# A change to a kernel

A Trainium2 kernel in raw Bass. Each change is traced through the code before it is run; then its result is given, and at the end why.

## The inputs

From the reference program:

~~~python
kernel_name = 'mk_pixart_seq_d2_seqx_r2_0ed7fa'
~~~

The reference program's inputs, by name, type and shape:

~~~text
x: float32 [8, 224, 512]
cond_1024: float32 [8, 512]
ctx_1024: float32 [8, 750, 512]
L0_xcond_ln1_w: float32 [1024, 512]
L0_xcond_ln1_b: float32 [1024]
L0_xcond_ln2_w: float32 [1024, 512]
L0_xcond_ln2_b: float32 [1024]
L0_xcond_ln3_w: float32 [1024, 512]
L0_xcond_ln3_b: float32 [1024]
L0_xcond_qkv_w: float32 [1536, 512]
L0_xcond_sa_out_w: float32 [512, 512]
L0_xcond_q_w: float32 [512, 512]
L0_xcond_k_w: float32 [512, 512]
L0_xcond_v_w: float32 [512, 512]
L0_xcond_ca_out_w: float32 [512, 512]
L0_xcond_ffn_w1: float32 [2048, 512]
L0_xcond_ffn_b1: float32 [2048]
L0_xcond_ffn_w2: float32 [512, 2048]
L0_xcond_ffn_b2: float32 [512]
L1_xcond_W_mod: float32 [512, 3072]
L1_xcond_b_mod: float32 [3072]
L1_xcond_W_qkv: float32 [512, 1536]
L1_xcond_b_qkv: float32 [1536]
L1_xcond_W_proj: float32 [512, 512]
L1_xcond_b_proj: float32 [512]
L1_xcond_W_qc: float32 [512, 512]
L1_xcond_b_qc: float32 [512]
L1_xcond_W_kvc: float32 [512, 1024]
L1_xcond_b_kvc: float32 [1024]
L1_xcond_W_cproj: float32 [512, 512]
L1_xcond_b_cproj: float32 [512]
L1_xcond_W_mlp1: float32 [512, 2048]
L1_xcond_b_mlp1: float32 [2048]
L1_xcond_W_mlp2: float32 [2048, 512]
L1_xcond_b_mlp2: float32 [512]
~~~

## The kernel

This version passes the check below. Parts that the changes do not touch are left out, as marked.

~~~python
from contextlib import ExitStack
import numpy as np
import concourse.bass as bass
from concourse import mybir
F32 = mybir.dt.float32
F32R = mybir.dt.float32r
BF16 = mybir.dt.bfloat16
ALU = mybir.AluOpType
ACT = mybir.ActivationFunctionType
AX = mybir.AxisListType
B, N, D = 8, 224, 512
NC = 750
H, HD = 16, 32
FF = 2048
P = 128
KT = D // P
TT, TP = 2, 112
HG = P // HD
NG = H // HG
SCALE = HD ** -0.5
# ... lines 21 to 26 stand in the diff
    def __init__(self, sem):
        self.sem, self.base, self.per = sem, CREDIT, 0
    def at(self, rnd, n):
        rnd, ahead = rnd if isinstance(rnd, tuple) else (rnd, 0)
        return rnd * self.per + (self.base + ahead * self.per + n)
class Signals:
    def __init__(self, nc, ctx):
        def new(name):
            self.all[name] = Tally(ctx.enter_context(nc.semaphore(name)))
            return self.all[name]
        self.all = {}
        self.const = new("const")
        self.c_in = new("c_in")
        self.c_silu = new("c_silu")
        self.m_raw0 = new("m_raw0")
        self.m_raw1 = new("m_raw1")
        self.tr_full = new("tr_full")
# ... lines 44 to 51 stand in the diff
        self.res_in = new("res_in")
        self.ctx_in = new("ctx_in")
        self.gate_in = new("gate_in")
        self.fill0 = new("fill0")
        self.fill1 = new("fill1")
        self.x_out = new("x_out")
        self.two_waits = new("two_waits")
        self.stats = new("stats")
        self.ln_var = new("ln_var")
        self.rstd = new("rstd")
        self.xn_ready = new("xn_ready")
# ... lines 63 to 70 left out
        self.y_full, self.y_free = new("y_full"), new("y_free")
        self.xm_ready = new("xm_ready")
        self.xm_hi = new("xm_hi")
        self.xm_lo = new("xm_lo")
# ... lines 75 to 96 left out
        self.up_full = new("up_full")
        self.g_flat = new("g_flat")
        self.g_hi = new("g_hi")
        self.g_lo = new("g_lo")
        self.down_done = new("down_done")
        self.y_mid = new("y_mid")
        self.y_gate = new("y_gate")
        self.y_ready = new("y_ready")
    def plan(self, **per):
        for tally in self.all.values():
            tally.per = 0
        for name, n in per.items():
            self.all[name].per = n
    def close(self, once, rounds):
# ... lines 111 to 145 stand in the diff
        wv = w.rearrange("(k p) n -> p k n", p=P)
        chunks += [wv[:, :, c:c + D] for c in range(0, w.shape[1], D)]
    NV = len(chunks)
    with ExitStack() as ctx:
        def sb(name, shape, dt=F32):
            return ctx.enter_context(nc.sbuf_tensor(name, shape, dt))
        raw = sb("mod_raw", [P, 2, KT, D])
        cond = sb("cond", [P, 2, KT, B])
        rows = sb("mod_rows_sb", [B, NV, D])
        bias = sb("mod_bias", [B, NV, D])
        ps_rows = ctx.enter_context(nc.psum_tensor("ps_rows", [B, 2, D], F32))
        ps_vec = ctx.enter_context(nc.psum_tensor("ps_vec", [P, NV, KT, B], F32))
        s.plan(m_raw0=16 * NV // 2, m_raw1=16 * NV // 2, c_in=32 + 16 * 4, tr_full=NV, tr_free=NV, mod_rows=1,
             const=CONSTS, c_silu=1, gates_out=32)
# ... lines 160 to 217 left out
CONSTS = 8
# ... lines 219 to 231 left out
def ln_vector_stats(dve, s, rnd, x, st, mv, tiles, pad, stats, var):
    for i in range(tiles):
        dve.bn_stats(st[:, i, :], x[:, i, :]).then_inc(stats.sem, 1)
    dve.wait_ge(stats.sem, stats.at(rnd, tiles))
    dve.tensor_copy(pad[:, 0:1], pad[:, 1:2])
    for i in range(tiles):
        dve.bn_aggr(mv[:, i, :], st[:, i, :]).then_inc(var.sem, 1)
def ln_pool_rstd(pool, s, rnd, mv, rs, eps, nh, tiles, var, rstd):
    pool.wait_ge(var.sem, var.at(rnd, tiles))
    pool.wait_ge(rstd.sem, rstd.at(rnd, 0))
    pool.tensor_tensor(rs[:, 0, :], mv[:, :, 1], eps, ALU.add).then_inc(rstd.sem, 1)
    pool.wait_ge(rstd.sem, rstd.at(rnd, 1))
    pool.tensor_tensor(rs[:, 1, :], rs[:, 0, :], nh, ALU.pow).then_inc(rstd.sem, 1)
def ln_vector_apply(dve, s, rnd, x, mv, rs, tiles, rstd, ready):
    dve.wait_ge(rstd.sem, rstd.at(rnd, 2))
    for i in range(tiles):
        dve.tensor_scalar(x[:, i, :], x[:, i, :], mv[:, i, 0:1], rs[:, 1, i:i + 1],
                          ALU.subtract, ALU.mult).then_inc(ready.sem, 1)
class Attention:
    def __init__(self, cross, layer):
        self.cross, self.layer = cross, layer
        self.keys = NC if cross else N
        self.kp = 125 if cross else TP
        self.tiles = self.keys // self.kp
# ... lines 256 to 261 left out
        self.rope = layer == 0
# ... lines 263 to 266 left out
        before = [(db - 1, e) for db, e in [w for w in body if w[1][0] in self.per_kind][-2:]]
# ... lines 268 to 283 left out
    def f(self, g, u):
        return [("f", g, u, k) for k in range(KT)]
    def v(self, *tiles):
        return [("v", i, k) for i in tiles for k in range(KT)]
    def prepare(self):
        m = [("m", 0, u) for u in range(self.mu)]
        half = self.mu // 2
        out = [("cln",)] * self.cross + [("ctx", i) for i in range(8 if self.cross else 0)]
        out += [("ln",)] + [("x", i) for i in range(2)]
        def group(g):
            fs = [self.f(g, u) for u in range(self.fu)]
            hs = [[("h", g, u)] for u in range(self.fu)]
# ... lines 296 to 306 stand in the diff
        def weave(main, fill):
            out, n = [], 0
            for i, e in enumerate(main):
                out.append(e)
# ... lines 311 to 342 left out
        ctx = mark([("ctx", i) for i in range(8)], 1)
# ... lines 344 to 356 left out
def attention_phase(nc, s, t, io, cross, layer, x_src, x_dst):
    a = Attention(cross, layer)
    ln = 3 * layer + int(cross)
    biased = layer == 1
    pre = "c" if cross else "s"
    with ExitStack() as ctx:
        def sb(name, shape, dt=F32):
# ... lines 364 to 383 stand in the diff
        xm = sb("xm", [P, 2, N])
        xh, xl = sb("xh", [P, KT, N], F32R), sb("xl", [P, KT, N], F32R)
        if cross:
            craw = craw_all[0:125]
            cst, cmv, crs = sb("cst", [125, 6, 6]), sb("cmv", [125, 6, 2]), sb("crs", [125, 2, 6])
            ch, cl = sb("ch", [P, KT, NC], F32R), sb("cl", [P, KT, NC], F32R)
            src = sb("src", [P, 2, NC + N], F32R)
            stk = sb("stk", [P, 2, HG, NC + N], F32R)
        else:
            src = sb("src", [P, 2, 4, 2, N], F32R)
            st2 = sb("st2", [P, 2, 2, HG, 2, N], F32R)
        kvh, kvl = (ch, cl) if cross else (xh, xl)
        wid = 376 if cross else N
# ... lines 397 to 407 stand in the diff
            ym = sb("ym", [TP, D])
            bq, bk = sb("bq", [P, KT]), sb("bk", [P, KT])
            bv, bo = sb("bv", [P, D]), sb("bo", [P, D])
            gate = sb("gate", [TP, D]) if not cross else None
        wk = psum("wk", [P, 2, 512])
# ... lines 413 to 428 left out
        def sum_pair(eng, b, g, c):
# ... lines 430 to 432 left out
            if c == 0:
                eng.wait_ge(s.sum_done.sem, s.sum_done.at(b, g))
                eng.tensor_tensor(es[:], tile[0], tile[1], ALU.add).then_inc(s.e_sum.sem, 1)
            else:
                for k in range(2):
                    eng.wait_ge(s.e_sum.sem, s.e_sum.at(b, e_count(cs) + k))
                    eng.tensor_tensor(es[:], es[:], tile[k], ALU.add).then_inc(s.e_sum.sem, 1)
        def f_width(u):
            return a.kcols[u][1] - a.kcols[u][0] if u < len(a.kcols) else N
        def f_dst(g, u, half):
            isq = u == a.fu - 1
            if not cross:
                return src[:, g // 2, 2 * isq + half, g % 2, :]
# ... lines 446 to 456 stand in the diff
             s_full=NG * HG * a.pairs, s_free=NG * HG * a.pairs, shift_full=NG * 2, shift_free=NG * 2,
             av_done=NG * a.pairs, sum_done=NG, stats=TT, ln_var=TT, rstd=2, xn_ready=TT,
             cstats=6 * cn, cvar=6 * cn, crstd=2 * cn, cn_ready=6 * cn,
             xm_ready=KT // 2, xm_hi=KT, xm_lo=KT, cx_hi=8 * cross,
# ... lines 461 to 467 stand in the diff
        xv = x_src.rearrange("b (t p) d -> b p t d", p=TP)
# ... lines 469 to 491 stand in the diff
                if cross:
                    sp.wait_ge(s.ctx_full.sem, s.ctx_full.at(r, 0))
                    sp.dma_start(craw[:], io["ctx"][at].rearrange("(t p) d -> p t d", p=125)).then_inc(s.ctx_in.sem, 16)
            def refill(r, i):
                if cross:
# ... lines 497 to 501 left out
                    rows = [slice(HD * j, HD * (j + 1)) for j in range(HG)]
                    for j in range(HG):
                        sp.dma_start(f32(stk[0:HD, i % 2, j, 0:NC]), f32(src[rows[j], 1, 0:NC])).then_inc(sem, 16)
# ... lines 505 to 520 left out
            def batch(b, more):
                if more:
                    load((b, 1), b + 1)
                if gated:
                    sp.wait_ge(s.y_gate.sem, s.y_gate.at(b, 0))
                    sp.dma_start(gate[:], io["gates"][0, b].partition_broadcast(TP)).then_inc(s.gate_in.sem, 16)
                sp.wait_ge(s.x_out.sem, s.x_out.at(b, 0))
                sp.dma_start(res[:], xv[b]).then_inc(s.res_in.sem, 16)
# ... lines 529 to 531 left out
                if more:
                    refill((b, 1), 0)
                    refill((b, 1), 1)
# ... lines 535 to 540 stand in the diff
                batch(b, True)
            batch(B - 1, False)
# ... lines 543 to 549 stand in the diff
                    i = (g * a.pairs + c) * HG + j
                    if c == 0 and j in (0, 2):
                        pe.wait_ge(s.shift_free.sem, s.shift_free.at(r, 2 * g + j // 2 + 1))
                    pe.wait_ge(s.s_free.sem, s.s_free.at(r, i - 1))
                    for k in range(2):
                        kt = 2 * c + k
                        mm = pe.matmul(ps_s[0:a.kp, i % 2, k * N:(k + 1) * N],
                                       kstack(g, j, STACKM, kt * a.kp, (kt + 1) * a.kp),
                                       qstack(g, j, STACKM, 0, N), start=True, stop=True)
                    mm.then_inc(s.s_full.sem, 1)
# ... lines 560 to 593 left out
                def shifts(r, g, half):
                    pe.wait_ge(s.m_ready.sem, s.m_ready.at(r, 2 * g + half + 1))
                    pe.wait_ge(s.shift_free.sem, s.shift_free.at(r, 2 * g + half))
                    for j in (2 * half, 2 * half + 1):
                        for q in range(TT):
                            c0 = (j % 2) * N + q * TP
                            mm = pe.matmul(ps_shift[STACK:STACKM, c0:c0 + TP], mhl[:, j, q, :],
                                           t.ident_bf[0:TP, 0:TP], start=True, stop=True)
                    mm.then_inc(s.shift_full.sem, 1)
                for db, e, bank, user in events:
                    kind, r = e[0], (b, db)
                    if user is not None and (kind not in ("f", "v") or e[-1] == 0):
# ... lines 606 to 612 stand in the diff
                        for i in range(3):
                            mm = pe.transpose(to[:, i * 125:(i + 1) * 125], craw[:, 3 * half + i, k * P:(k + 1) * P],
                                              t.ident[0:125, 0:125])
                        mm.then_inc(s.ctx_full.sem, 1)
                    elif kind == "x":
                        if e[1] == 0:
                            pe.wait_ge(s.xn_ready.sem, s.xn_ready.at(r, TT))
                        for k in range(2):
                            for i in range(TT):
                                c0 = k * N + i * TP
                                kk = 2 * e[1] + k
                                mm = pe.transpose(to[:, c0:c0 + TP], xa[:, i, kk * P:(kk + 1) * P],
# ... lines 625 to 674 left out
                pe.wait_ge(free[e[0]].sem, free[e[0]].at(0, a.nth(e) + 1))
            with pe.Fori(0, B - 1) as b:
                batch(b, a.body)
# ... lines 678 to 695 stand in the diff
                    elif kind == "ln":
                        dve.wait_ge(s.x_in.sem, s.x_in.at(r, 16))
                        ln_vector_stats(dve, s, r, xa, stt[0:TP], mv[0:TP], TT, t.pad, s.stats, s.ln_var)
                        ln_vector_apply(dve, s, r, xa, mv[0:TP], rs[0:TP, :, 0:TT], TT, s.rstd, s.xn_ready)
                    elif kind == "ctx":
                        k, half = e[1] // 2, e[1] % 2
                        c = slice(375 * half, 375 * half + 375)
                        dve.wait_ge(s.cx_hi.sem, s.cx_hi.at(r, e[1] + 1))
                        dve.tensor_tensor(cl[:, k, c], fr[:, 0:375], f32(ch[:, k, c]), ALU.subtract).then_inc(s.ctx_free.sem, 1)
# ... lines 705 to 763 left out
                    elif kind == "y":
# ... lines 765 to 770 left out
                        if biased:
                            dve.wait_ge(s.y_free.sem, s.y_free.at(r, i))
                            dve.tensor_tensor(ym[:], y, bo[0:TP, :], ALU.add).then_inc(s.y_mid.sem, 1)
                            dve.wait_ge(s.y_mid.sem, s.y_mid.at(r, i + 1))
                            y = ym[:]
                            if gated:
                                dve.tensor_tensor(ym[:], ym[:], gate[:], ALU.mult).then_inc(s.y_gate.sem, 1)
                                dve.wait_ge(s.y_gate.sem, s.y_gate.at(r, i + 1))
                        dve.tensor_tensor(res[:, i, :], res[:, i, :], y, ALU.add).then_inc(s.y_free.sem, 1)
            batch(0, a.prologue)
            with dve.Fori(0, B - 1) as b:
                batch(b, a.body)
# ... lines 783 to 793 stand in the diff
                        if e[1] == 0:
                            act.wait_ge(s.f_full.sem, s.f_full.at(r, 0))
                            act.wait_ge(s.v_full.sem, s.v_full.at(r, 0))
                        act.activation(ch[:, k, c], wk[:, bank, 0:375], ACT.Copy).then_inc(s.cx_hi.sem, 1)
                    elif kind == "x":
                        for kk in range(2):
                            k = 2 * e[1] + kk
                            if kk == 0:
                                act.wait_ge(s.xm_ready.sem, s.xm_ready.at(r, e[1] + 1))
                            else:
                                act.wait_ge(s.x_free.sem, s.x_free.at(r, e[1] + 1))
                            act.activation(xh[:, k, :], xm[:, k % 2, :], ACT.Copy).then_inc(s.xm_hi.sem, 1)
# ... lines 806 to 835 left out
                    elif kind == "d":
                        g = e[1]
                        act.wait_ge(s.a_flat.sem, s.a_flat.at(r, g + 1))
                        act.activation(ah[:, g, :], af[:], ACT.Copy).then_inc(s.a_hi.sem, 1)
            batch(0, a.prologue)
            with act.Fori(0, B - 1) as b:
                batch(b, a.body)
# ... lines 843 to 848 stand in the diff
                    if kind == "cln" and biased:
                        ln_pool_rstd(pool, s, r, cmv, crs, t.eps[0:125, 1, 0:6], t.neghalf[0:125, 0:6], 6, s.cvar, s.crstd)
                    elif kind == "ln":
                        ln_pool_rstd(pool, s, r, mv[0:TP, 0:TT], rs[0:TP, :, 0:TT], t.eps[0:TP, layer, 0:TT],
                                     t.neghalf[0:TP, 0:TT], TT, s.ln_var, s.rstd)
                    elif kind == "x":
                        for kk in range(2):
                            k = 2 * e[1] + kk
                            pool.wait_ge(s.xm_hi.sem, s.xm_hi.at(r, k + 1))
                            pool.tensor_tensor(xl[:, k, :], xm[:, k % 2, :], f32(xh[:, k, :]), ALU.subtract).then_inc(s.xm_lo.sem, 1)
                    elif kind == "f" and a.rope and e[-1] == KT - 1:
                        _, g, u, _ = e
# ... lines 861 to 883 left out
def feed_forward(nc, s, t, io, layer, x_src, x_dst):
    ln = 3 * layer + 2
    PB = 2
    T4 = PB * TT
    M = PB * N
    FC = FF // P
    gated = layer == 1
    LAG = 2
    HS = 3
    with ExitStack() as ctx:
        def sb(name, shape, dt=F32):
# ... lines 895 to 902 stand in the diff
        xh, xl = sb("xh", [P, KT, M], F32R), sb("xl", [P, KT, M], F32R)
        hf = sb("hf", [P, 2, M])
        hh, hl = sb("hh", [P, HS, M], F32R), sb("hl", [P, HS, M], F32R)
        b1 = sb("b1_col", [P, FC])
        b2 = sb("b2_all", [TP, D])
        ym = sb("ym", [TP, D])
        gate = sb("gate", [TP, PB, D]) if gated else None
        ps_u = ctx.enter_context(nc.psum_tensor(f"f{layer}_u", [P, 3, 512], F32))
# ... lines 911 to 917 stand in the diff
        yv = x_dst.rearrange("(r b) (t p) d -> r p (b t) d", p=TP, b=PB)
# ... lines 919 to 930 stand in the diff
                        sp.dma_start(gate[:, i, :], io["gates"][1, PB * r + i].partition_broadcast(TP)).then_inc(s.gate_in.sem, 16)
                sp.wait_ge(s.x_out.sem, s.x_out.at(r, 0))
# ... lines 933 to 1030 stand in the diff
        def sb(name, shape, dt=F32):
            return ctx.enter_context(nc.sbuf_tensor(name, shape, dt))
        self.ident = sb("ident", [P, P])
        self.ident_bf = sb("ident_bf", [P, P], BF16)
        self.ones = sb("ones", [P, HD])
        self.neghalf = sb("neghalf", [P, 8])
        self.eps = sb("eps", [P, 2, 8])
        self.pad = sb("pad", [P, 2])
        self.mod = sb("mod", [P, 6, 2, KT, B])
# ... lines 1040 to 1050 left out
        for layer in range(2):
# ... lines 1052 to 1056 left out
    half = HD // 2
# ... lines 1058 to 1061 left out
def kernel(**inputs):
# ... lines 1063 to 1067 left out
    cos, sin = rope_tables()
# ... lines 1069 to 1085 left out
    io = {k: nc.dram_tensor(k, v.shape, F32, kind="ExternalInput").ap() for k, v in arrays.items()}
    io["out"] = nc.dram_tensor("out", (B, N, D), F32, kind="ExternalOutput").ap()
    for k in ("x1", "x2", "x3"):
        io[k] = nc.dram_tensor(k, (B, N, D), F32, kind="Internal").ap()
    io["gates"] = nc.dram_tensor("gates", (2, B, D), F32, kind="Internal").ap()
# ... lines 1091 to 1093 left out
~~~

## The check

Each version is built for the chip and then run in the instruction-level simulator with its race detector on. The run must end, and the outputs must be finite and agree with the reference within bounds. A version can fail by a data race, a semaphore race, a deadlock, NaN or inf, wrong values, a read of memory that it has not written, or a refusal by the build. The simulator fills memory that was never written with NaN and refuses most reads of bytes that still belong to an earlier tile. The race detector takes semaphore waits and drains, with what follows from them, as order. Queue order serves between TensorE's matmuls and transposes, except in the row-tile case below; on another engine it does not order a compute instruction's write after an earlier compute instruction's read, whatever the distance. It also counts as data races, when nothing orders them, two engines on one PSUM bank and 32-partition quadrant, reads included; two matmuls from different row tiles of one tiling mode into one bank and quadrant; and two Pool instructions in which different Q7 cores both read or both write the same 16 partitions, the cores being counted from each operand's start partition. A wait on an engine's compute instruction covers its earlier compute instructions. Most reads of SBUF or PSUM bytes last written under another tensor's name are refused, padding included.

## Change 1, to the kernel above

~~~diff
--- before.py
+++ after.py
@@ -21,6 +21,7 @@
 STACK = 3 * HD
 STACKM = STACK + 2
 CHUNK = 1024
+SLOTS = 6
 SWAP = [(i + HD // 2) % HD for i in range(HD)]
 CREDIT = 16
 class Tally:
@@ -44,8 +45,7 @@
         self.tr_free = new("tr_free")
         self.mod_rows = new("mod_rows")
         self.gates_out = new("gates_out")
-        self.w_raw0 = new("w_raw0")
-        self.w_raw1 = new("w_raw1")
+        self.w_raw = [new(f"w_raw{i}") for i in range(SLOTS)]
         self.w_hi = new("w_hi")
         self.w_lo = new("w_lo")
         self.x_in = new("x_in")
@@ -111,35 +111,38 @@
         for name, tally in self.all.items():
             tally.base += tally.per * (1 if name in once else rounds)
             tally.per = 0
-ONCE = ("w_raw0", "w_raw1", "w_hi", "w_lo", "c_in", "const")
+ONCE = tuple(f"w_raw{i}" for i in range(SLOTS)) + ("w_hi", "w_lo", "c_in", "const")
 def f32(ap):
     return ap.bitcast(F32)
 def three_passes(pe, out, w_hi, w_lo, x_hi, x_lo, first, last):
     pe.matmul(out, w_hi, x_hi, start=first, stop=False)
     pe.matmul(out, w_hi, x_lo, start=False, stop=False)
     return pe.matmul(out, w_lo, x_hi, start=False, stop=last)
-def weight_chunks(w, hi, lo):
-    rows, cols = w.shape
-    wv = w.rearrange("(k p) n -> p k n", p=P)
-    step = next(c for c in (CHUNK, 768, 512) if cols % c == 0)
-    return [(wv[:, k, c:c + step], hi[:, k, c:c + step], lo[:, k, c:c + step])
-            for k in range(rows // P) for c in range(0, cols, step)]
+def weight_chunks(w, cols, hi, lo):
+    raw = w.rearrange("(k p) n -> p k n", p=P)[:, :, cols]
+    rows, wide = raw.shape[1], raw.shape[2]
+    n = min(CHUNK, wide)
+    step = CHUNK // n
+    return [tuple(x[:, k:k + step, c:c + n] for x in (raw, hi, lo)) for k in range(0, rows, step) for c in range(0, wide, n)]
+def staged(stage, chunks, i):
+    return stage[i % len(stage)].rearrange("p (k n) -> p k n", k=chunks[i][0].shape[1])
 def weights_sync(sp, s, chunks, stage):
+    n = len(stage)
     for i, (raw, _, _) in enumerate(chunks):
-        if i >= 2:
-            sp.wait_ge(s.w_lo.sem, s.w_lo.at(0, i - 1))
-        sp.dma_start(stage[:, i % 2, 0:raw.shape[1]], raw).then_inc((s.w_raw0, s.w_raw1)[i % 2].sem, 16)
-def weights_scalar(act, s, chunks, stage):
-    for i, (raw, hi, _) in enumerate(chunks):
-        act.wait_ge((s.w_raw0, s.w_raw1)[i % 2].sem, (s.w_raw0, s.w_raw1)[i % 2].at(0, 16 * (i // 2 + 1)))
-        act.activation(hi, stage[:, i % 2, 0:raw.shape[1]], ACT.Copy).then_inc(s.w_hi.sem, 1)
-def weights_vector(dve, s, chunks, stage):
-    for i, (raw, hi, lo) in enumerate(chunks):
-        dve.wait_ge(s.w_hi.sem, s.w_hi.at(0, i + 1))
-        dve.tensor_tensor(lo, stage[:, i % 2, 0:raw.shape[1]], f32(hi), ALU.subtract).then_inc(s.w_lo.sem, 1)
-def weights_plan(chunks):
-    n = len(chunks)
-    return dict(w_raw0=16 * ((n + 1) // 2), w_raw1=16 * (n // 2), w_hi=n, w_lo=n)
+        if i >= n:
+            sp.wait_ge(s.w_lo.sem, s.w_lo.at(0, i - n + 1))
+        sp.dma_start(staged(stage, chunks, i), raw).then_inc(s.w_raw[i % n].sem, 16)
+def weight_scalar(act, s, chunks, stage, i):
+    n = len(stage)
+    act.wait_ge(s.w_raw[i % n].sem, s.w_raw[i % n].at(0, 16 * (i // n + 1)))
+    act.activation(chunks[i][1], staged(stage, chunks, i), ACT.Copy).then_inc(s.w_hi.sem, 1)
+def weight_vector(dve, s, chunks, stage, i):
+    _, hi, lo = chunks[i]
+    dve.wait_ge(s.w_hi.sem, s.w_hi.at(0, i + 1))
+    dve.tensor_tensor(lo, staged(stage, chunks, i), f32(hi), ALU.subtract).then_inc(s.w_lo.sem, 1)
+def weights_plan(chunks, stage):
+    c, n = len(chunks), len(stage)
+    return dict(w_hi=c, w_lo=c, **{f"w_raw{i}": 16 * len(range(i, c, n)) for i in range(n)})
 def modulation(nc, s, t, io):
     chunks = []
     for w in (io["ln1_w"], io["ln2_w"], io["ln3_w"], io["W_mod"]):
@@ -296,11 +299,13 @@
             if self.cross:
                 return fs[0] + fs[1] + hs[0] + hs[1] + fs[2] + hs[2]
             return fs[0] + fs[1] + hs[0] + hs[1]
+        w = [("w", i) for i in range(8)]
+        out += w[:4]
         if self.cross:
-            out += group(0) + self.v(0, 1, 2) + group(1) + self.v(3, 4, 5) + self.f(2, 0) + self.f(2, 1)
+            out += group(0) + w[4:6] + self.v(0, 1, 2) + group(1) + self.v(3, 4, 5) + self.f(2, 0) + self.f(2, 1)
         else:
-            out += group(0) + group(1) + self.v(0, 1) + group(2) + group(3)
-        return [(0, e) for e in out + m[:half] + [("t", 0, 0)] + m[half:] + [("t", 0, 1)] * self.cross]
+            out += group(0) + w[4:6] + group(1) + self.v(0, 1) + group(2) + group(3)
+        return [(0, e) for e in out + m[:half] + w[6:] + [("t", 0, 0)] + m[half:] + [("t", 0, 1)] * self.cross]
     def step(self, g):
         def mark(events, ahead=0):
             return [(ahead, e) for e in events]
@@ -364,20 +369,16 @@
             return ctx.enter_context(nc.sbuf_tensor(f"{pre}{layer}_{name}", shape, dt))
         def psum(name, shape):
             return ctx.enter_context(nc.psum_tensor(f"{pre}{layer}_ps_{name}", shape, F32))
-        names = dict(k="wk", q="wq", v="wv", o="wo")
-        W = {}
-        if cross:
-            srcs = {n: io[f"{'c' if cross else 's'}{layer}_{n}"] for n in ("wk", "wv", "wq", "wo")}
-            for n in srcs:
-                W[n] = (sb(n + "_hi", [P, KT, D], F32R), sb(n + "_lo", [P, KT, D], F32R))
-            chunks = [c for n in ("wk", "wv", "wq", "wo") for c in weight_chunks(srcs[n], *W[n])]
-        else:
-            wq = (sb("qkv_hi", [P, KT, 3 * D], F32R), sb("qkv_lo", [P, KT, 3 * D], F32R))
-            W["wq"], W["wk"], W["wv"] = [tuple(h[:, :, i * D:(i + 1) * D] for h in wq) for i in range(3)]
-            W["wo"] = (sb("wo_hi", [P, KT, D], F32R), sb("wo_lo", [P, KT, D], F32R))
-            chunks = weight_chunks(io[f"s{layer}_qkv"], *wq) + weight_chunks(io[f"s{layer}_wo"], *W["wo"])
+        order = ("wk", "wq", "wv", "wo")
+        W = {n: (sb(n + "_hi", [P, KT, D], F32R), sb(n + "_lo", [P, KT, D], F32R)) for n in order}
+        chunks = []
+        for n in order:
+            if cross or n == "wo":
+                src, at = io[f"{pre}{layer}_{n}"], 0
+            else:
+                src, at = io[f"s{layer}_qkv"], D * ("wq", "wk", "wv").index(n)
+            chunks += weight_chunks(src, slice(at, at + D), *W[n])
         craw_all = sb("craw", [P, 6, D]) if cross else None
-        stage = craw_all[:, 0:4].rearrange("p (s a) n -> p s (a n)", s=2) if cross else sb("stage", [P, 2, CHUNK])
         xa = sb("xa", [TP, TT, D])
         res = sb("res", [TP, TT, D])
         stt, mv, rs = sb("st", [P, 8, 6]), sb("mv", [P, 8, 2]), sb("rs", [P, 2, 8])
@@ -397,11 +398,15 @@
         fa, fs = sb("fa", [P, 2, wid]), sb("fs", [P, 2, wid]) if a.rope else None
         if a.rope:
             cos, sin = sb("cos", [P, a.keys]), sb("sin", [P, a.keys])
-        vt = sb("vt", [a.kp, a.tiles, D])
+        vt_all = sb("vt", [P, a.tiles, D])
+        vt = vt_all[0:a.kp]
         mx, mhl = sb("mx", [TP, HG, TT]), sb("mhl", [TP, HG, TT, 2], BF16)
         mx2 = sb("mx2", [TP, HG, TT, 2]) if cross else None
-        pt = sb("pt", [a.kp, 2, HG, 2, N])
+        pt_all = sb("pt", [P, 2 * HG * 2 * N])
+        pt = pt_all[0:a.kp].rearrange("p (s h k n) -> p s h k n", s=2, h=HG, k=2)
         es = sb("es", [a.kp, HG, N])
+        spare = (vt_all if cross else sb("raw", [P, 6, D])).rearrange("p (c a) d -> p c (a d)", a=2)
+        stage = [pt_all[:, i * CHUNK:(i + 1) * CHUNK] for i in range(3)] + [spare[:, i, :] for i in range(3)]
         rec, af = sb("rec", [P, N]), sb("af", [P, N])
         ah, al = sb("ah", [P, NG, N], F32R), sb("al", [P, NG, N], F32R)
         if biased:
@@ -446,11 +451,11 @@
             return src[:, half, NC:] if isq else src[:, 1 - half, a.kcols[u][0]:a.kcols[u][1]]
         slots = 2
         dmas = 16 if cross else 12
-        nchunks = len(chunks)
         nf = NG * a.fu
         gated = biased and not cross
         cn = biased and cross
-        s.plan(**weights_plan(chunks), x_in=16, res_in=16, ctx_in=16 * cross, gate_in=16 * gated,
+        ncin = 2 * a.rope + 4 * biased
+        s.plan(**weights_plan(chunks, stage), x_in=16, res_in=16, ctx_in=16 * cross, gate_in=16 * gated,
              fill0=16 * dmas * a.fills, fill1=16 * dmas * a.fills, x_out=16,
              ctx_full=a.per_kind["ctx"], ctx_free=a.per_kind["ctx"], x_full=2, x_free=2,
              f_full=nf, f_free=nf, v_full=a.tiles, v_free=a.tiles, y_full=TT, y_free=TT, max_full=NG * a.mu, max_free=NG * a.mu,
@@ -461,7 +466,7 @@
              f_cos=nf * a.rope, f_sin=nf * a.rope, f_flat=nf * a.rope, f_hi=nf, f_lo=nf,
              m_top=2 * NG, m_ready=2 * NG, m_rows=2 * NG * cross, e_sum=NG * (2 * a.pairs - 1),
              a_rec=NG, a_flat=NG, a_hi=NG, a_lo=NG, y_mid=TT * biased, y_gate=TT * gated,
-             c_in=16 * 6, const=2)
+             c_in=16 * ncin, const=2)
         full = dict(ctx=s.ctx_full, x=s.x_full, f=s.f_full, v=s.v_full, y=s.y_full)
         free = dict(ctx=s.ctx_free, x=s.x_free, f=s.f_free, v=s.v_free, y=s.y_free)
         block = ctx.enter_context(nc.Block())
@@ -469,23 +474,6 @@
         yv = x_dst.rearrange("b (t p) d -> b p t d", p=TP)
         @block.sync
         def _(sp):
-            n = 0
-            if a.rope:
-                sp.dma_start(cos[:], io["cos"][:, 0:a.keys]).then_inc(s.c_in.sem, 16)
-                sp.dma_start(sin[:], io["sin"][:, 0:a.keys]).then_inc(s.c_in.sem, 16)
-                n += 2
-            if biased:
-                for dst, name in ((bq, "bq"), (bk, "bk")):
-                    sp.dma_start(dst[:], io[f"{pre}_{name}"]).then_inc(s.c_in.sem, 16)
-                for dst, name in ((bv, "bv"), (bo, "bo")):
-                    sp.dma_start(dst[:], io[f"{pre}_{name}"].partition_broadcast(P)).then_inc(s.c_in.sem, 16)
-                n += 4
-            while n < 6:
-                sp.dma_start(stt[:, 0, 0:2], io["cos"][:, 0:2]).then_inc(s.c_in.sem, 16)
-                n += 1
-                sp.wait_ge(s.c_in.sem, s.c_in.at(0, 16 * n))
-            weights_sync(sp, s, chunks, stage)
-            sp.wait_ge(s.w_lo.sem, s.w_lo.at(0, nchunks))
             def load(r, at):
                 sp.wait_ge(s.x_full.sem, s.x_full.at(r, 0))
                 sp.dma_start(xa[:], xv[at]).then_inc(s.x_in.sem, 16)
@@ -535,6 +523,15 @@
                 sp.wait_ge(s.y_free.sem, s.y_free.at(b, TT))
                 sp.dma_start(yv[b], res[:]).then_inc(s.x_out.sem, 16)
             load(0, 0)
+            if a.rope:
+                sp.dma_start(cos[:], io["cos"][:, 0:a.keys]).then_inc(s.c_in.sem, 16)
+                sp.dma_start(sin[:], io["sin"][:, 0:a.keys]).then_inc(s.c_in.sem, 16)
+            if biased:
+                for dst, name in ((bq, "bq"), (bk, "bk")):
+                    sp.dma_start(dst[:], io[f"{pre}_{name}"]).then_inc(s.c_in.sem, 16)
+                for dst, name in ((bv, "bv"), (bo, "bo")):
+                    sp.dma_start(dst[:], io[f"{pre}_{name}"].partition_broadcast(P)).then_inc(s.c_in.sem, 16)
+            weights_sync(sp, s, chunks, stage)
             refill(0, 0)
             refill(0, 1)
             with sp.Fori(0, B - 1) as b:
@@ -543,7 +540,6 @@
             sp.wait_ge(s.x_out.sem, s.x_out.at(B, 0))
         @block.tensor
         def _(pe):
-            pe.wait_ge(s.w_lo.sem, s.w_lo.at(0, nchunks))
             pe.wait_ge(s.const.sem, s.const.at(0, 2))
             def batch(b, events):
                 def scores(r, g, c, j):
@@ -606,7 +602,10 @@
                         db0, e0 = user
                         pe.wait_ge(free[e0[0]].sem, free[e0[0]].at((b, db0), a.nth(e0) + 1))
                     to = wk[:, bank, :] if bank is not None else None
-                    if kind == "ctx":
+                    if kind == "w":
+                        if e[1] % 2:
+                            pe.wait_ge(s.w_lo.sem, s.w_lo.at(0, e[1] + 1))
+                    elif kind == "ctx":
                         k, half = e[1] // 2, e[1] % 2
                         if e[1] == 0:
                             pe.wait_ge(s.cn_ready.sem, s.cn_ready.at(r, 6)) if biased else pe.wait_ge(s.ctx_in.sem, s.ctx_in.at(r, 16))
@@ -678,18 +677,17 @@
             batch(B - 1, a.last)
         @block.vector
         def _(dve):
-            stack = stk[STACK:STACKM].rearrange("p a h n -> p (a h n)") if cross else \
-                st2[STACK:STACKM, :, 0].rearrange("p a h g n -> p a (h g n)")
-            dve.memset(f32(stack), -1.0).then_inc(s.const.sem, 2)
-            weights_vector(dve, s, chunks, stage)
-            dve.wait_ge(s.c_in.sem, s.c_in.at(0, 96))
             def batch(b, events):
                 for db, e, bank, user in events:
                     kind, r = e[0], (b, db)
                     if bank is not None and (kind not in ("f", "v") or e[-1] == KT - 1):
                         dve.wait_ge(full[kind].sem, full[kind].at(r, a.nth(e) + 1))
                         fr = wk[:, bank, :]
-                    if kind == "cln" and biased:
+                    if kind == "w":
+                        weight_vector(dve, s, chunks, stage, e[1])
+                        if e[1] == 0 and ncin:
+                            dve.wait_ge(s.c_in.sem, s.c_in.at(0, 16 * ncin))
+                    elif kind == "cln" and biased:
                         dve.wait_ge(s.ctx_in.sem, s.ctx_in.at(r, 16))
                         ln_vector_stats(dve, s, r, craw, cst, cmv, 6, t.pad, s.cstats, s.cvar)
                         ln_vector_apply(dve, s, r, craw, cmv, crs, 6, s.crstd, s.cn_ready)
@@ -783,11 +781,12 @@
             batch(B - 1, a.last)
         @block.scalar
         def _(act):
-            weights_scalar(act, s, chunks, stage)
             def batch(b, events):
                 for db, e, bank, user in events:
                     kind, r = e[0], (b, db)
-                    if kind == "ctx":
+                    if kind == "w":
+                        weight_scalar(act, s, chunks, stage, e[1])
+                    elif kind == "ctx":
                         k, half = e[1] // 2, e[1] % 2
                         c = slice(375 * half, 375 * half + 375)
                         act.wait_ge(s.ctx_full.sem, s.ctx_full.at(r, e[1] + 1))
@@ -843,6 +842,10 @@
             batch(B - 1, a.last)
         @block.gpsimd
         def _(pool):
+            stack = stk[STACK:STACKM].rearrange("p a h n -> p (a h n)") if cross else \
+                st2[STACK:STACKM, :, 0].rearrange("p a h g n -> p a (h g n)")
+            pool.memset(f32(stack), -1.0).then_inc(s.const.sem, 2)
+            pool.wait_ge(s.const.sem, s.const.at(0, 2))
             def batch(b, events):
                 for db, e, bank, user in events:
                     kind, r = e[0], (b, db)
@@ -895,8 +898,10 @@
             return ctx.enter_context(nc.sbuf_tensor(f"f{layer}_{name}", shape, dt))
         w1 = (sb("w1_hi", [P, KT, FF], F32R), sb("w1_lo", [P, KT, FF], F32R))
         w2 = (sb("w2_hi", [P, FC, D], F32R), sb("w2_lo", [P, FC, D], F32R))
-        chunks = weight_chunks(io[f"f{layer}_w1"], *w1) + weight_chunks(io[f"f{layer}_w2"], *w2)
-        stage = sb("stage", [P, 2, CHUNK])
+        chunks = weight_chunks(io[f"f{layer}_w1"], slice(0, FF), *w1) + weight_chunks(io[f"f{layer}_w2"], slice(0, D), *w2)
+        n1 = len(chunks) // 2
+        raw = sb("raw", [P, 4, CHUNK])
+        stage = [raw[:, i, :] for i in range(4)]
         xa, res = sb("xa", [TP, T4, D]), sb("res", [TP, T4, D])
         stt, mv, rs = sb("st", [TP, T4, 6]), sb("mv", [TP, T4, 2]), sb("rs", [TP, 2, T4])
         xm = sb("xm", [P, 2, M])
@@ -911,7 +916,7 @@
         ps_t = ctx.enter_context(nc.psum_tensor(f"f{layer}_t", [P, 512], F32))
         ps_y = ctx.enter_context(nc.psum_tensor(f"f{layer}_y", [P, T4, 512], F32))
         R = B // PB
-        s.plan(**weights_plan(chunks), c_in=32, x_in=16, res_in=16, gate_in=16 * PB * gated, x_out=16,
+        s.plan(**weights_plan(chunks, stage), c_in=32, x_in=16, res_in=16, gate_in=16 * PB * gated, x_out=16,
              stats=T4, ln_var=T4, rstd=2, xn_ready=T4, tr_full=KT, xm_ready=KT, tr_free=KT, xm_hi=KT, xm_lo=KT,
              up_full=FC, g_flat=FC, g_hi=FC, g_lo=FC, down_done=FC - 1, y_full=T4, y_mid=T4, y_gate=T4 * gated, y_ready=T4)
         xv = x_src.rearrange("(r b) (t p) d -> r p (b t) d", p=TP, b=PB)
@@ -919,12 +924,12 @@
         block = ctx.enter_context(nc.Block())
         @block.sync
         def _(sp):
-            sp.dma_start(b1[:], io[f"f{layer}_b1"]).then_inc(s.c_in.sem, 16)
-            sp.dma_start(b2[:], io[f"f{layer}_b2"].partition_broadcast(TP)).then_inc(s.c_in.sem, 16)
-            weights_sync(sp, s, chunks, stage)
-            with sp.Fori(0, R) as r:
+            def load(r, at):
                 sp.wait_ge(s.tr_full.sem, s.tr_full.at(r, 0))
-                sp.dma_start(xa[:], xv[r]).then_inc(s.x_in.sem, 16)
+                sp.dma_start(xa[:], xv[at]).then_inc(s.x_in.sem, 16)
+            def run(r, more):
+                if more:
+                    load((r, 1), r + 1)
                 if gated:
                     sp.wait_ge(s.y_gate.sem, s.y_gate.at(r, 0))
                     for i in range(PB):
@@ -933,98 +938,160 @@
                 sp.dma_start(res[:], xv[r]).then_inc(s.res_in.sem, 16)
                 sp.wait_ge(s.y_ready.sem, s.y_ready.at(r, T4))
                 sp.dma_start(yv[r], res[:]).then_inc(s.x_out.sem, 16)
+            load(0, 0)
+            sp.dma_start(b1[:], io[f"f{layer}_b1"]).then_inc(s.c_in.sem, 16)
+            sp.dma_start(b2[:], io[f"f{layer}_b2"].partition_broadcast(TP)).then_inc(s.c_in.sem, 16)
+            weights_sync(sp, s, chunks, stage)
+            run(0, True)
+            with sp.Fori(1, R - 1) as r:
+                run(r, True)
+            run(R - 1, False)
             sp.wait_ge(s.x_out.sem, s.x_out.at(R, 0))
+        def events(first, more):
+            ahead = [(0, ("ln",))] + [(0, ("x", k)) for k in range(KT)] + [(0, ("w", i)) for i in range(n1)]
+            out = ahead if first else []
+            for f in range(FC):
+                out.append((0, ("u", f)))
+                if first and n1 + f < len(chunks):
+                    out.append((0, ("w", n1 + f)))
+                if f == 8 and more:
+                    out.append((1, ("ln",)))
+                if LAG <= f < FC - 1:
+                    out.append((0, ("d", f - LAG)))
+            x = [(1, ("x", k)) for k in range(KT)] if more else []
+            out += x[:1] + [(0, ("d", FC - 3))] + x[1:3] + [(0, ("d", FC - 2))] + x[3:] + [(0, ("d", FC - 1)), (0, ("y",))]
+            return out
         @block.tensor
         def _(pe):
-            pe.wait_ge(s.w_lo.sem, s.w_lo.at(0, len(chunks)))
-            with pe.Fori(0, R) as r:
-                pe.wait_ge(s.xn_ready.sem, s.xn_ready.at(r, T4))
-                for k in range(KT):
-                    pe.wait_ge(s.tr_free.sem, s.tr_free.at(r, k))
-                    for i in range(T4):
-                        mm = pe.transpose(ps_t[:, i * TP:(i + 1) * TP], xa[:, i, k * P:(k + 1) * P], t.ident[0:TP, 0:TP])
-                    mm.then_inc(s.tr_full.sem, 1)
-                pe.wait_ge(s.xm_lo.sem, s.xm_lo.at(r, KT))
-                def up(f):
-                    pe.wait_ge(s.g_flat.sem, s.g_flat.at(r, f - 2))
-                    for k in range(KT):
+            def run(r0, first, more):
+                for dr, e in events(first, more):
+                    kind, r = e[0], (r0, dr)
+                    if kind == "x":
+                        k = e[1]
+                        if k == 0:
+                            pe.wait_ge(s.xn_ready.sem, s.xn_ready.at(r, T4))
+                        pe.wait_ge(s.tr_free.sem, s.tr_free.at(r, k))
+                        for i in range(T4):
+                            mm = pe.transpose(ps_t[:, i * TP:(i + 1) * TP], xa[:, i, k * P:(k + 1) * P], t.ident[0:TP, 0:TP])
+                        mm.then_inc(s.tr_full.sem, 1)
+                    elif kind == "u":
+                        f = e[1]
+                        if f == 0:
+                            if first:
+                                pe.wait_ge(s.w_lo.sem, s.w_lo.at(0, n1))
+                            pe.wait_ge(s.xm_lo.sem, s.xm_lo.at(r, KT))
+                        pe.wait_ge(s.g_flat.sem, s.g_flat.at(r, f - 2 if f else 0))
                         c = slice(f * P, (f + 1) * P)
-                        mm = three_passes(pe, ps_u[:, f % 3, 0:M], w1[0][:, k, c], w1[1][:, k, c],
-                                          xh[:, k, :], xl[:, k, :], k == 0, k == KT - 1)
-                    mm.then_inc(s.up_full.sem, 1)
-                def down(f):
-                    pe.wait_ge(s.g_lo.sem, s.g_lo.at(r, f + 1))
-                    if f == 0:
-                        pe.wait_ge(s.y_ready.sem, s.y_ready.at(r, 0))
-                    for i in range(T4):
-                        c = slice(i * TP, (i + 1) * TP)
-                        mm = three_passes(pe, ps_y[0:TP, i, :], hh[:, f % HS, c], hl[:, f % HS, c],
-                                          w2[0][:, f, :], w2[1][:, f, :], f == 0, f == FC - 1)
-                        if f == FC - 1:
-                            mm.then_inc(s.y_full.sem, 1)
-                    if f < FC - 1:
-                        mm.then_inc(s.down_done.sem, 1)
-                for f in range(FC + LAG):
-                    if f < FC:
-                        up(f)
-                    if f >= LAG:
-                        down(f - LAG)
+                        for k in range(KT):
+                            mm = three_passes(pe, ps_u[:, f % 3, 0:M], w1[0][:, k, c], w1[1][:, k, c],
+                                              xh[:, k, :], xl[:, k, :], k == 0, k == KT - 1)
+                        mm.then_inc(s.up_full.sem, 1)
+                    elif kind == "d":
+                        f = e[1]
+                        if first and f % 2 == 0:
+                            pe.wait_ge(s.w_lo.sem, s.w_lo.at(0, n1 + f // 2 + 1))
+                        pe.wait_ge(s.g_lo.sem, s.g_lo.at(r, f + 1))
+                        if f == 0:
+                            pe.wait_ge(s.y_ready.sem, s.y_ready.at(r, 0))
+                        for i in range(T4):
+                            c = slice(i * TP, (i + 1) * TP)
+                            mm = three_passes(pe, ps_y[0:TP, i, :], hh[:, f % HS, c], hl[:, f % HS, c],
+                                              w2[0][:, f, :], w2[1][:, f, :], f == 0, f == FC - 1)
+                            if f == FC - 1:
+                                mm.then_inc(s.y_full.sem, 1)
+                        if f < FC - 1:
+                            mm.then_inc(s.down_done.sem, 1)
+            run(0, True, True)
+            with pe.Fori(1, R - 1) as r:
+                run(r, False, True)
+            run(R - 1, False, False)
         @block.vector
         def _(dve):
-            weights_vector(dve, s, chunks, stage)
-            dve.wait_ge(s.c_in.sem, s.c_in.at(0, 32))
-            with dve.Fori(0, R) as r:
-                dve.wait_ge(s.x_in.sem, s.x_in.at(r, 16))
-                ln_vector_stats(dve, s, r, xa, stt, mv, T4, t.pad, s.stats, s.ln_var)
-                ln_vector_apply(dve, s, r, xa, mv, rs, T4, s.rstd, s.xn_ready)
-                for k in range(KT):
-                    dve.wait_ge(s.tr_full.sem, s.tr_full.at(r, k + 1))
-                    dve.wait_ge(s.xm_lo.sem, s.xm_lo.at(r, k - 1))
-                    for i in range(PB):
-                        c = slice(i * N, (i + 1) * N)
-                        dve.tensor_scalar(xm[:, k % 2, c], ps_t[:, c], t.mod[:, ln, 0, k, bass.ds(r * PB + i, 1)],
-                                          t.mod[:, ln, 1, k, bass.ds(r * PB + i, 1)], ALU.mult, ALU.add).then_inc((s.xm_ready, s.tr_free)[i].sem, 1)
-                for f in range(FC):
-                    dve.wait_ge(s.g_hi.sem, s.g_hi.at(r, f + 1))
-                    dve.tensor_tensor(hl[:, f % HS, :], hf[:, f % 2, :], f32(hh[:, f % HS, :]), ALU.subtract).then_inc(s.g_lo.sem, 1)
-                dve.wait_ge(s.res_in.sem, s.res_in.at(r, 16))
-                if gated:
-                    dve.wait_ge(s.gate_in.sem, s.gate_in.at(r, 16 * PB))
-                for i in range(T4):
-                    dve.wait_ge(s.y_full.sem, s.y_full.at(r, i + 1))
-                    dve.wait_ge(s.y_ready.sem, s.y_ready.at(r, i))
-                    dve.tensor_tensor(ym[:], ps_y[0:TP, i, :], b2[:], ALU.add).then_inc(s.y_mid.sem, 1)
-                    dve.wait_ge(s.y_mid.sem, s.y_mid.at(r, i + 1))
-                    if gated:
-                        dve.tensor_tensor(ym[:], ym[:], gate[:, i // TT, :], ALU.mult).then_inc(s.y_gate.sem, 1)
-                        dve.wait_ge(s.y_gate.sem, s.y_gate.at(r, i + 1))
-                    dve.tensor_tensor(res[:, i, :], res[:, i, :], ym[:], ALU.add).then_inc(s.y_ready.sem, 1)
+            def run(r0, first, more):
+                for dr, e in events(first, more):
+                    kind, r = e[0], (r0, dr)
+                    if kind == "w":
+                        weight_vector(dve, s, chunks, stage, e[1])
+                    elif kind == "ln":
+                        dve.wait_ge(s.x_in.sem, s.x_in.at(r, 16))
+                        ln_vector_stats(dve, s, r, xa, stt, mv, T4, t.pad, s.stats, s.ln_var)
+                        ln_vector_apply(dve, s, r, xa, mv, rs, T4, s.rstd, s.xn_ready)
+                    elif kind == "x":
+                        k = e[1]
+                        dve.wait_ge(s.tr_full.sem, s.tr_full.at(r, k + 1))
+                        dve.wait_ge(s.xm_lo.sem, s.xm_lo.at(r, k - 1))
+                        for i in range(PB):
+                            c = slice(i * N, (i + 1) * N)
+                            at = bass.ds((r0 + dr) * PB + i, 1)
+                            dve.tensor_scalar(xm[:, k % 2, c], ps_t[:, c], t.mod[:, ln, 0, k, at], t.mod[:, ln, 1, k, at],
+                                              ALU.mult, ALU.add).then_inc((s.xm_ready, s.tr_free)[i].sem, 1)
+                    elif kind == "u":
+                        f = e[1]
+                        dve.wait_ge(s.g_hi.sem, s.g_hi.at(r, f + 1))
+                        dve.tensor_tensor(hl[:, f % HS, :], hf[:, f % 2, :], f32(hh[:, f % HS, :]), ALU.subtract).then_inc(s.g_lo.sem, 1)
+                    elif kind == "y":
+                        if first:
+                            dve.wait_ge(s.c_in.sem, s.c_in.at(0, 32))
+                        dve.wait_ge(s.res_in.sem, s.res_in.at(r, 16))
+                        if gated:
+                            dve.wait_ge(s.gate_in.sem, s.gate_in.at(r, 16 * PB))
+                        for i in range(T4):
+                            dve.wait_ge(s.y_full.sem, s.y_full.at(r, i + 1))
+                            dve.wait_ge(s.y_ready.sem, s.y_ready.at(r, i))
+                            dve.tensor_tensor(ym[:], ps_y[0:TP, i, :], b2[:], ALU.add).then_inc(s.y_mid.sem, 1)
+                            dve.wait_ge(s.y_mid.sem, s.y_mid.at(r, i + 1))
+                            if gated:
+                                dve.tensor_tensor(ym[:], ym[:], gate[:, i // TT, :], ALU.mult).then_inc(s.y_gate.sem, 1)
+                                dve.wait_ge(s.y_gate.sem, s.y_gate.at(r, i + 1))
+                            dve.tensor_tensor(res[:, i, :], res[:, i, :], ym[:], ALU.add).then_inc(s.y_ready.sem, 1)
+            run(0, True, True)
+            with dve.Fori(1, R - 1) as r:
+                run(r, False, True)
+            run(R - 1, False, False)
         @block.scalar
         def _(act):
-            weights_scalar(act, s, chunks, stage)
-            act.wait_ge(s.c_in.sem, s.c_in.at(0, 32))
-            with act.Fori(0, R) as r:
-                for k in range(KT):
-                    act.wait_ge(s.tr_free.sem, s.tr_free.at(r, k + 1))
-                    act.activation(xh[:, k, :], xm[:, k % 2, :], ACT.Copy).then_inc(s.xm_hi.sem, 1)
-                for f in range(FC):
-                    act.wait_ge(s.up_full.sem, s.up_full.at(r, f + 1))
-                    act.wait_ge(s.g_lo.sem, s.g_lo.at(r, f - 1))
-                    act.activation(hf[:, f % 2, :], ps_u[:, f % 3, 0:M], (ACT.Gelu, ACT.Gelu_apprx_tanh)[layer],
-                                   bias=b1[:, f:f + 1]).then_inc(s.g_flat.sem, 1)
-                    act.wait_ge(s.g_flat.sem, s.g_flat.at(r, f + 1))
-                    if f < HS:
-                        act.wait_ge(s.y_full.sem, s.y_full.at(r, 0))
-                    else:
-                        act.wait_ge(s.down_done.sem, s.down_done.at(r, f - HS + 1))
-                    act.activation(hh[:, f % HS, :], hf[:, f % 2, :], ACT.Copy).then_inc(s.g_hi.sem, 1)
+            def run(r0, first, more):
+                for dr, e in events(first, more):
+                    kind, r = e[0], (r0, dr)
+                    if kind == "w":
+                        weight_scalar(act, s, chunks, stage, e[1])
+                    elif kind == "x":
+                        k = e[1]
+                        act.wait_ge(s.tr_free.sem, s.tr_free.at(r, k + 1))
+                        act.activation(xh[:, k, :], xm[:, k % 2, :], ACT.Copy).then_inc(s.xm_hi.sem, 1)
+                    elif kind == "u":
+                        f = e[1]
+                        if first and f == 0:
+                            act.wait_ge(s.c_in.sem, s.c_in.at(0, 32))
+                        act.wait_ge(s.up_full.sem, s.up_full.at(r, f + 1))
+                        act.wait_ge(s.g_lo.sem, s.g_lo.at(r, f - 1))
+                        act.activation(hf[:, f % 2, :], ps_u[:, f % 3, 0:M], (ACT.Gelu, ACT.Gelu_apprx_tanh)[layer],
+                                       bias=b1[:, f:f + 1]).then_inc(s.g_flat.sem, 1)
+                        act.wait_ge(s.g_flat.sem, s.g_flat.at(r, f + 1))
+                        if f < HS:
+                            act.wait_ge(s.y_full.sem, s.y_full.at(r, 0))
+                        else:
+                            act.wait_ge(s.down_done.sem, s.down_done.at(r, f - HS + 1))
+                        act.activation(hh[:, f % HS, :], hf[:, f % 2, :], ACT.Copy).then_inc(s.g_hi.sem, 1)
+            run(0, True, True)
+            with act.Fori(1, R - 1) as r:
+                run(r, False, True)
+            run(R - 1, False, False)
         @block.gpsimd
         def _(pool):
-            with pool.Fori(0, R) as r:
-                ln_pool_rstd(pool, s, r, mv, rs, t.eps[0:TP, layer, 0:T4], t.neghalf[0:TP, 0:T4], T4, s.ln_var, s.rstd)
-                for k in range(KT):
-                    pool.wait_ge(s.xm_hi.sem, s.xm_hi.at(r, k + 1))
-                    pool.tensor_tensor(xl[:, k, :], xm[:, k % 2, :], f32(xh[:, k, :]), ALU.subtract).then_inc(s.xm_lo.sem, 1)
+            def run(r0, first, more):
+                for dr, e in events(first, more):
+                    kind, r = e[0], (r0, dr)
+                    if kind == "ln":
+                        ln_pool_rstd(pool, s, r, mv, rs, t.eps[0:TP, layer, 0:T4], t.neghalf[0:TP, 0:T4], T4, s.ln_var, s.rstd)
+                    elif kind == "x":
+                        k = e[1]
+                        pool.wait_ge(s.xm_hi.sem, s.xm_hi.at(r, k + 1))
+                        pool.tensor_tensor(xl[:, k, :], xm[:, k % 2, :], f32(xh[:, k, :]), ALU.subtract).then_inc(s.xm_lo.sem, 1)
+            run(0, True, True)
+            with pool.Fori(1, R - 1) as r:
+                run(r, False, True)
+            run(R - 1, False, False)
     s.close(ONCE, R)
 class Tables:
     def __init__(self, nc, ctx):
~~~

### Trace

1. Hunks in order.
- `SLOTS = 6`; `w_raw0/1` become the list `w_raw`; `ONCE` names all six.
- `weight_chunks`, `staged`, `weights_sync`, `weight_scalar`, `weight_vector`, `weights_plan`: chunks of 1024 elements over a list of slots.
- `prepare`: events `("w", i)` among the others.
- Attention buffers: weights in order wk, wq, wv, wo; stage is three slices of `pt_all` plus three of `vt_all` (cross) or `raw` (self).
- Plan: `c_in=16 * ncin`.
- SP: `load(0, 0)` first, then constants, weights, refills. PE's whole-weight wait goes; `w` waits arrive. DVE's memset goes to Pool. DVE and ACT get `w` branches.
- Feed forward: four-slot stage, shared `events`, LayerNorm and transposes of round r+1 inside round r, loops split 0 / 1..R-2 / R-1.

2. Chunk shapes. For a 512-column weight, n=512 and step=2, so k is 0 and 2: two chunks each, eight in attention, matching `range(8)`. Chunks 0,1 are wk; 2,3 wq; 4,5 wv; 6,7 wo. Each is [128,2,512], and `staged` splits 1024 into the same shape. For w1, n=1024 and step=1 give 4×2=8 chunks of [128,1,1024]; for w2, 16/2=8 chunks. So `n1`=8 and chunk 8+i holds rows 2i and 2i+1. In self the column offset `("wq","wk","wv").index(n)` gives q 0, k 512, v 1024, the same layout as the removed split. Values agree.

3. Slot reuse. Could a DMA overwrite a chunk still being read? Chunk 6 takes slot 0 after `s.w_lo.at(0, i - n + 1)` = 1. DVE raises that by reading slot 0, having waited `w_hi` 1, so ACT's read is over as well. In feed forward chunk 4 waits 1 and chunk 15 waits 12. Each `w_raw` gets its next DMA only after that chain, so a wait of 16·(i//n+1) cannot be filled by a later DMA. `weights_plan` for slot 0: attention 32 (chunks 0, 6), feed forward 64. Balanced.

4. Does PE meet each weight after its split? `w[:4]` precede `group(0)`, and odd events wait `w_lo` 2 and 4: wk and wq ready. `w[4:6]` come before any `v` (cross) and before group(1) and `v` (self): wait 6. `w[6:]` gives 8 before the first `t`. ACT's hi is implied by `w_lo`, since DVE waited `w_hi`.

5. Do vt and pt overlap live data? In cross, slots 3..5 are vt tiles 0-1, 2-3, 4-5, with chunks 3, 4, 5. The vt writer is in lines left out, but `v` results come from PE matmuls issued after `w_lo` 6, so a writer behind `v_full` follows all three chunks' readers. pt slots 0..2 hold chunks 0,1,2,6,7. The writes of pt are also left out; probabilities follow scores, and scores come after the prologue's `w7`, where PE waited 8. The `pt` view covers rows 0:kp under the same tensor name, so no foreign name arises. In cross `craw` is no longer staging, so loading it at once collides with nothing.

6. The removed waits. Constants: DVE waits `c_in` 16·ncin inside event w0, before w1's instruction. PE's `w_lo` 2 therefore follows all constants, and every `f` result follows PE. Pool's use of sin hangs behind `f`. ncin is 2 in layer 0 and 4 in layer 1, matching the DMAs issued. Earlier events (cln, ctx, ln, x) show no use of the biases.

7. The memset on Pool: SBUF rows 96:98, legal for Pool. PE's opening `const` 2 wait remains; refill DMAs shown write rows 0:HD and other row blocks below 96. A later shift write into those rows follows `shift_full` from PE, thus after the memset.

8. Deadlock in the attention prologue? SP needs `w_lo` 1 and 2 before its refills. DVE reaches w0 and w1 after cln, ctx, ln and x, which need only `load`. First use of a refill is in group results or `m`, later in every stream. No cycle.

9. Feed forward, round 0. PE u0 waits `w_lo` 8; w0..w7 sit before u0 on ACT and DVE. Then DVE runs u0, w8, u1, w9, u2. PE d0 waits 9, raised before u1; d2 waits 10; d14 waits 16. SP leaves `weights_sync` once w11 (after u3) is done, then `load((0,1),1)` waits `tr_full` at base+4, all transposes of round 0. DVE's next `ln` after u8 waits `x_in` at base+32. Reachable.

10. The tail: PE runs u15, x0', d13, x1', x2', d14, x3', d15; DVE runs u15, x0'..x3', y. ACT u15 needs `down_done` 13, that is d12, issued after u14 and before u15. d13 needs `g_lo` 14, from DVE before x0'. x1' needs `tr_free` 1 from DVE x0'. d15 needs `g_lo` 16. No cycle.

11. Overwrites by the early x'. ACT writes `xh` after its own u15 wait on `up_full` 16, so every up matmul of the round is finished; Pool's `xl` write waits `xm_hi` behind that. `xm` slot 0 waits `xm_lo` at base+per−1=3 in units of the round, covering k=2; slot 1 waits 4. `mv` and `rs`: DVE's earlier `tr_full` waits follow PE's `xn_ready` wait, so the old apply reads are over before bn_aggr and Pool rewrite them. `bn_stats` follows the old bn_aggr through `rstd`.

12. PSUM: 3 + 1 + 4 = 8 banks. u0 now waits `g_flat` at(r,0), so all three banks are free; u1 is covered by it. d0 waits `y_ready` at(r,0). `ps_t` goes back and forth by `tr_full` and `tr_free`. `hh` for f<3 waits the previous `y_full`.

13. Loop edges: Fori covers 1 and 2; `run(R - 1, False, False)` issues no ahead event. The mod index peaks at (2+1)·2+1=7 of 8. `x_in`, `tr_full` and `rstd` each total four rounds.

14. Space, feed forward layer 1: weights 131072, raw 16384, xa and res 16384, statistics 160, xm 3584, xh/xl 14336, hf 3584, hh/hl 10752, b1 64, b2 and ym 4096, gate 4096: 204512. Printed tables add 2536, making 207048. The Trainium skill's SBUF page gives about 208 KiB usable; about 5,800 remain for any table in lines left out. Self attention grows by 4096 and has no large context buffers.

15. Forecast: no fault was found. The riskiest new access is staging in pt and vt, closed by PE's `pe.wait_ge(s.w_lo.sem, s.w_lo.at(0, e[1] + 1))` at w5 and w7. Residual doubt lies in left-out writers and left-out tables. It should pass.

Verdict before the run: it passes the check (chance of passing: 82 in 100).

### Result

The version passed the check.

## Why change 1 passed

A near version failed with a data race:

~~~text
RaceCondition: Serialization hazard (Pool instruction with Q7 core 0 writing SBUF partitions 96-111 then Pool instruction with Q7 core 6 writing SBUF partitions 96-111): the earlier instruction is Pool instruction #14 and engine Pool is only synchronized with Pool instructions through #13 when the current instruction issues; two Q7 cores both reading, or both writing, the same 16 SBUF partitions at the same time can corrupt data and hang the Pool engine (seen on trn2 hardware). Make the Pool engine wait for the earlier instruction's completion before it issues the current one.
Earlier instruction:
[cut]
~~~

From that version to this one:

~~~diff
--- before.py
+++ after.py
@@ -846,4 +846,5 @@
                 st2[STACK:STACKM, :, 0].rearrange("p a h g n -> p a (h g n)")
             pool.memset(f32(stack), -1.0).then_inc(s.const.sem, 2)
+            pool.wait_ge(s.const.sem, s.const.at(0, 2))
             def batch(b, events):
                 for db, e, bank, user in events:
~~~

The weakest place is the memset that the change moves to Pool. It starts at `STACK`, which is 96, so Pool writes partitions 96 and 97 with Q7 core 0, as cores are counted from the operand's start. The next compute instruction on Pool in self attention is likely the first `tensor_tensor` of `ln_pool_rstd`: it writes `rs[0:TP, ...]`, 112 rows from partition 0, so core 6 writes 96 to 111. Different tensors, same 16 partitions, two cores.

Its own waits are `var` and `rstd`. `var` comes from DVE's `bn_aggr`, which never waited for the memset, so neither orders the pair. `pool.wait_ge(s.const.sem, s.const.at(0, 2))` does: the memset adds the 2, and Pool issues nothing more until it has finished. The near version lacks only that line. Its message shows the case: core 0 then core 6 writing 96-111, with the earlier #14 and Pool synchronised only through #13; #14 is likely the memset.

The rule is in the check and the message; the message reports the hazard on trn2 hardware. The Trainium skill's GPSIMD page agrees that consecutive Pool instructions are no barrier between cores. Before the change the memset ran on DVE, where no such pair existed.

The trace in hindsight. Yet the deciding risk was not reached: step 7 stops at "legal for Pool" and PE's `const` wait, and neither it nor step 15 names the new Pool wait or the core count. Step 15 calls staging in `pt` and `vt` the riskiest access instead. The space total of step 14 recounts to 207048, and the slot waits of steps 3, 9 and 11 hold.

Steps 5 and 7 rested partly on left-out lines: the writers of `vt` and `pt`, the remaining refill rows and the later shift writes. Step 14 left room for unseen tables. The pass settles these in the check, with the deadlock questions of steps 8 to 10.

To carry over. When a memset or other instruction that starts at a partition above 0 moves to Pool, count the Q7 cores from its start and from the next Pool operand's start, and look for a Pool wait on its completion if two cores write the same 16 partitions, even in different tensors.
